# A change to a kernel

A Trainium2 kernel in Tile for eight cores. Each change is traced through the code before it is run; then its result is given, and at the end why.

## The inputs

From the reference program:

~~~python
kernel_name = 'mk_seq_preln_d1_jaxref_r4_17151c'
_drawn_inputs = setup_float32
def setup_float32(seed: int=0):
    np.random.seed(seed)
    _w = jnp.asarray
    def _L0_attn_setup():
        import jax, jax.numpy as jnp
        import numpy as np
        DIM_MODEL = 512
        DQK = 64
        DV = 64
        NUM_HEADS = 32
        NUM_GROUPS = 8
        H_PER_G = NUM_HEADS // NUM_GROUPS
        ROPE_THETA = 10000.0
        RMS_EPS = 1e-06
        def _rope(x):
            d = x.shape[-1]
            s = x.shape[-2]
            inv_freq = 1.0 / ROPE_THETA ** (jnp.arange(0, d, 2, dtype=jnp.float32) / d)
            ang = jnp.arange(s, dtype=jnp.float32)[:, None] * inv_freq[None, :]
            cos, sin = (jnp.cos(ang), jnp.sin(ang))
            x1, x2 = (x[..., :d // 2], x[..., d // 2:])
            return jnp.concatenate([x1 * cos - x2 * sin, x2 * cos + x1 * sin], axis=-1)
        key = jax.random.key(0)
        k1, k2, k3 = jax.random.split(key, 3)
        b, s = (2, 512)
        concat = NUM_HEADS * DQK + NUM_GROUPS * (DQK + DV)
        x = jax.random.normal(k1, (b, s, DIM_MODEL), dtype=jnp.float32)
        w_in = jax.random.normal(k2, (concat, DIM_MODEL), dtype=jnp.float32) * DIM_MODEL ** (-0.5)
        w_out = jax.random.normal(k3, (DIM_MODEL, NUM_HEADS * DV), dtype=jnp.float32) * (NUM_HEADS * DV) ** (-0.5)
        rms_w = jnp.ones((DIM_MODEL,), dtype=jnp.float32)
        return {'x': x, 'w_in': w_in, 'w_out': w_out, 'rms_w': rms_w}
    _L0_attn_in = _L0_attn_setup()
    def _L0_ffn_setup():
        import jax, jax.numpy as jnp
        import numpy as np
        D_MODEL = 512
        D_EXPERT = 2048
        EPS = 1e-08
        def ternary_quant(w):
            scale = jnp.mean(jnp.abs(w)) + EPS
            q = jnp.clip(jnp.round(w / scale), -1.0, 1.0) * scale
            return w + jax.lax.stop_gradient(q - w)
        key = jax.random.key(0)
        k_x, k_up, k_gate, k_down = jax.random.split(key, 4)
        std_in = 1.0 / np.sqrt(D_MODEL)
        std_exp = 1.0 / np.sqrt(D_EXPERT)
        return {'x': jax.random.normal(k_x, (4, 512, D_MODEL), dtype=jnp.float32), 'W_up': jax.random.normal(k_up, (D_EXPERT, D_MODEL), dtype=jnp.float32) * std_in, 'W_gate': jax.random.normal(k_gate, (D_EXPERT, D_MODEL), dtype=jnp.float32) * std_in, 'W_down': jax.random.normal(k_down, (D_MODEL, D_EXPERT), dtype=jnp.float32) * std_exp}
    _L0_ffn_in = _L0_ffn_setup()
    _d = {'L0_attn_x': _L0_attn_in['x'], 'L0_attn_w_in': _L0_attn_in['w_in'], 'L0_attn_w_out': _L0_attn_in['w_out'], 'L0_attn_rms_w': _L0_attn_in['rms_w'], 'L0_ffn_W_up': _L0_ffn_in['W_up'], 'L0_ffn_W_gate': _L0_ffn_in['W_gate'], 'L0_ffn_W_down': _L0_ffn_in['W_down']}
    _x0 = _d['L0_attn_x']
    _d['L0_attn_x'] = jax.random.normal(jax.random.fold_in(jax.random.key(0), 1), (1, 2048, 512), dtype=_x0.dtype)
    del _x0
    return _d
def setup_float32(seed=0):
    import zlib
    import numpy as np
    out = dict(_drawn_inputs(seed))
    spreads = {'L0_attn_rms_w': (1.0, 0.6)}
    factors = {}
    for name, (base, spread) in spreads.items():
        noise = np.random.default_rng([zlib.crc32(name.encode()), seed]).standard_normal(out[name].shape)
        drawn = base * np.exp(spread * noise) if base else spread * noise
        out[name] = jnp.asarray(drawn.astype(out[name].dtype))
    for name, factor in factors.items():
        out[name] = (out[name] * factor).astype(out[name].dtype)
    return out
def setup_inputs():
    return {k: jnp.asarray(v).astype(jnp.bfloat16) for k, v in setup_float32(0).items()}
~~~

## The kernel

This version passes the check below.

~~~python
import numpy as np
from concourse import mybir
import concourse.bass as bass
from concourse.kernels.custom_comms.mesh import tile_mesh_allgather_device, tile_mesh_alltoall_device
F = mybir.ActivationFunctionType
A = mybir.AluOpType
BF = mybir.dt.bfloat16
F32 = mybir.dt.float32
I32 = mybir.dt.int32
X = mybir.AxisListType.X
G = [list(range(8))]
CORES = ("core_a", "core_b", "hbm")
def input_shard_spec():
    return {
        "L0_attn_w_out": (None, CORES),
        "L0_ffn_W_up": (CORES, None),
        "L0_ffn_W_gate": (CORES, None),
        "L0_ffn_W_down": (None, CORES),
    }
def _tables():
    p = np.arange(128) % 64
    b0, b1, i = p // 32, (p // 16) % 2, p % 16
    f = b0 * 16 + i
    inv = 1.0 / 10000.0 ** (2.0 * f / 64.0)
    ang = np.arange(2048, dtype=np.float64)[None, :] * inv[:, None]
    cos = np.cos(ang)
    sin = np.sin(ang) * np.where(b1 == 0, -1.0, 1.0)[:, None]
    rope = np.stack([cos, sin], axis=1).astype(np.float32)
    d = b1 * 32 + b0 * 16 + i
    perm = np.zeros((64, 64), np.float32)
    perm[d[:64], p[:64]] = 1.0
    eye = np.eye(128, dtype=np.float32)
    pq = np.zeros((128, 128), np.float32)
    pq[:64, :64] = perm
    pq[64:, 64:] = perm
    pk = np.eye(128, dtype=np.float32)
    pk[:64, :64] = perm
    k = np.arange(128)[:, None]
    q = np.arange(128)[None, :]
    tri = (q >= k).astype(np.float32)
    misc = np.concatenate([eye, pq, pk, tri], axis=1)
    return rope, misc
def kernel(tc, ins, outs):
    nc = tc.nc
    x = ins["L0_attn_x"][0]
    w_in, w_out, rms = ins["L0_attn_w_in"], ins["L0_attn_w_out"], ins["L0_attn_rms_w"]
    W_up, W_gate, W_down = ins["L0_ffn_W_up"], ins["L0_ffn_W_gate"], ins["L0_ffn_W_down"]
    out = outs[0][0]
    rope_np, misc_np = _tables()
    import ml_dtypes
    rope_d = nc.inline_tensor(rope_np.astype(ml_dtypes.bfloat16), name="rope_tab")
    misc_d = nc.inline_tensor(misc_np.astype(ml_dtypes.bfloat16), name="misc_tab")
    sb = tc.sbuf_pool(name="sb", bufs=1)
    wk = tc.sbuf_pool(name="wk", bufs=2)
    with sb as sb, wk as wk, tc.psum_pool(name="pS", bufs=2) as pS, tc.psum_pool(
        name="pO", bufs=2
    ) as pO, tc.psum_pool(name="pM", bufs=2) as pM:
        woT = sb.tile([128, 8, 2, 512], BF, name="woT")
        x0, y0 = woT[:, 0:4, 0, :], woT[:, 0:4, 1, :]
        ones = sb.tile([128, 128], F32, name="ones")
        nc.vector.memset(ones[:], 1.0)
        warm = sb.tile([128, 1], F32, name="warm")
        nc.scalar.activation(warm[:], ones[:, 0:1], F.Exp)
        for h in range(2):
            eng = nc.scalar if h else nc.sync
            eng.dma_start(
                out=x0[:, 2 * h : 2 * h + 2, :],
                in_=x[256 * h : 256 * h + 256, :].rearrange("(a p) d -> p a d", p=128),
            )
        misc = sb.tile([128, 4, 128], BF, name="misc")
        nc.scalar.dma_start(out=misc[:], in_=misc_d[:, :].rearrange("p (a b) -> p a b", a=4))
        ident, permq, permk, tri = (misc[:, i, :] for i in range(4))
        pid = nc.sync.partition_id()
        xt = sb.tile([128, 2, 512], BF, name="xt")
        wi = sb.tile([128, 3, 512], BF, name="wi")
        rw = sb.tile([128, 4], BF, name="rw")
        nc.sync.dma_start(out=wi[0:64, 2, :], in_=w_in[bass.ds(pid * 64 + 2048, 64), :])
        nc.sync.dma_start(out=wi[64:128, 2, :], in_=w_in[bass.ds(pid * 64 + 2560, 64), :])
        with nc.allow_non_contiguous_dma(reason="512 values"):
            nc.scalar.dma_start(out=rw[:], in_=rms[:].rearrange("(k p) -> p k", p=128))
        nc.sync.dma_start(
            out=wi[:, 0:2, :],
            in_=w_in[bass.ds(pid * 256, 256), :].rearrange("(a p) d -> p a d", p=128),
        )
        for h in range(2):
            nc.sync.dma_start(
                out=xt[64 * h : 64 * h + 64, :, :],
                in_=x.rearrange("(i q) d -> q i d", i=2)[bass.ds(pid * 64 + 512 * h, 64), :, :],
            )
        rope = sb.tile([128, 4, 2, 512], BF, name="rope")
        wu = sb.tile([128, 2, 512], BF, name="wu")
        wg = sb.tile([128, 2, 512], BF, name="wg")
        wd = sb.tile([128, 4, 256], BF, name="wd")
        wo = sb.tile([128, 4, 256], BF, name="wo")
        k2 = sb.tile([128, 8, 128], BF, name="k2")
        vaug = sb.tile([128, 16, 65], BF, name="vaug")
        nc.gpsimd.memset(vaug[:], 1.0)
        st = sb.tile([128, 6, 6], F32, name="st")
        mv = sb.tile([128, 6, 2], F32, name="mv")
        vv = sb.tile([128, 8], F32, name="vv")
        rs = sb.tile([128, 8], F32, name="rs")
        nb = sb.tile([128, 2], F32, name="nb")
        rwf = sb.tile([128, 4], F32, name="rwf")
        xres = sb.tile([128, 2, 512], F32, name="xres")
        xresh = [sb.tile([128, 256], F32, name=f"xresh{i}") for i in range(2)]
        yTo = sb.tile([128, 4, 64, 4], BF, name="yTo")
        yTs = [sb.tile([128, 2, 512, 4], BF, name=f"yT{i}") for i in range(2)]
        def yT(c):
            return yTs[c // 2][:, c % 2, :, :]
        def rsqrt(dst, v, n, p=128, eng=nc.vector):
            h = wk.tile([p, n], I32, tag="rq_h")
            nc.vector.tensor_scalar(h[:], v.bitcast(I32), 1, None, A.arith_shift_right)
            g = wk.tile([p, n], I32, tag="rq_g")
            eng.tensor_scalar(g[:], h[:], -1.0, 1597463007.0, A.mult, A.add)
            cur = g[:].bitcast(F32)
            for it in range(2):
                t = wk.tile([p, n], F32, tag="rq_t")
                if n == 1 and eng is nc.vector:
                    if it == 0:
                        half = wk.tile([p, 1], F32, tag="rq_v")
                        eng.tensor_scalar(half[:], v, -0.5, None, A.mult)
                    eng.scalar_tensor_tensor(t[:], cur, half[:], cur, A.mult, A.mult)
                    nt = wk.tile([p, n], F32, tag="rq_n")
                    o = dst if it == 1 else nt[:]
                    eng.scalar_tensor_tensor(o, t[:], 1.5, cur, A.add, A.mult)
                    cur = o
                    continue
                eng.tensor_tensor(t[:], cur, cur, op=A.mult)
                if eng is nc.vector:
                    eng.scalar_tensor_tensor(t[:], t[:], -0.5, v, A.mult, A.mult)
                else:
                    eng.tensor_tensor(t[:], t[:], v, op=A.mult)
                    eng.tensor_scalar(t[:], t[:], -0.5, 1.5, A.mult, A.add)
                nt = wk.tile([p, n], F32, tag="rq_n")
                o = dst if it == 1 else nt[:]
                if eng is nc.vector:
                    eng.scalar_tensor_tensor(o, t[:], 1.5, cur, A.add, A.mult)
                else:
                    eng.tensor_tensor(o, t[:], cur, op=A.mult)
                cur = o
        def ln_factors(a, b, v, eng):
            for i in range(a, b):
                nc.vector.bn_aggr(mv[:, i, :], st[:, i, :])
            eng.tensor_scalar(vv[:, a:b], mv[:, a:b, 1], 1.0 + 1e-6, 1e-11, A.mult, A.add)
            if v > b:
                eng.tensor_scalar(vv[:, b:v], mv[:, a:b, 1], 1e-5, None, A.add)
            rsqrt(rs[:, a:v], vv[:, a:v], v - a, eng=eng)
        def ln_first():
            for i in range(4):
                nc.vector.bn_stats(st[:, i, :], x0[:, i, :])
            ln_factors(0, 4, 4, nc.vector)
            for i in range(4):
                nc.vector.tensor_scalar(
                    y0[:, i, :], x0[:, i, :], mv[:, i, 0:1], rs[:, i : i + 1], A.subtract, A.mult
                )
            for i in range(4):
                pool, tag = (pM, "mm") if i < 2 else (pO, "O")
                pt = pool.tile([128, 4, 128], BF, tag=tag)
                for k in range(4):
                    nc.tensor.transpose(pt[:, k, :], y0[:, i, 128 * k : 128 * k + 128], ident)
                dst = yT(0)[:, 128 * i : 128 * i + 128, :].rearrange("p t k -> p k t")
                if i % 2:
                    nc.scalar.activation(dst, pt[:], F.Copy)
                else:
                    nc.vector.tensor_copy(dst, pt[:])
            for j in range(2):
                nc.vector.bn_stats(st[:, 4 + j, :], xt[:, j, :])
        inter = []
        def tick():
            if inter:
                inter.pop(0)()
        def own_chain():
            V = nc.vector
            vo, ro = vv[:, 4:8], rs[:, 4:8]
            h = wk.tile([128, 4], I32, tag="oc_h", bufs=1)
            g = wk.tile([128, 4], I32, tag="oc_g", bufs=1)
            t = wk.tile([128, 4], F32, tag="oc_t", bufs=1)
            r = wk.tile([128, 4], F32, tag="oc_r", bufs=1)
            gf = g[:].bitcast(F32)
            def newton(dst, cur):
                return [
                    lambda: V.tensor_tensor(t[:], cur, cur, op=A.mult),
                    lambda: V.scalar_tensor_tensor(t[:], t[:], -0.5, vo, A.mult, A.mult),
                    lambda: V.scalar_tensor_tensor(dst, t[:], 1.5, cur, A.add, A.mult),
                ]
            inter.extend(
                [
                    lambda: V.bn_aggr(mv[:, 4, :], st[:, 4, :]),
                    lambda: V.bn_aggr(mv[:, 5, :], st[:, 5, :]),
                    lambda: V.tensor_scalar(vv[:, 4:6], mv[:, 4:6, 1], 1.0 + 1e-6, 1e-11, A.mult, A.add),
                    lambda: V.tensor_scalar(vv[:, 6:8], mv[:, 4:6, 1], 1e-5, None, A.add),
                    lambda: V.tensor_scalar(h[:], vo.bitcast(I32), 1, None, A.arith_shift_right),
                    lambda: V.tensor_scalar(g[:], h[:], -1.0, 1597463007.0, A.mult, A.add),
                ]
                + newton(r[:], gf)
                + newton(ro, r[:])
                + [lambda: V.scalar_tensor_tensor(nb[:], mv[:, 4:6, 0], -1.0, rs[:, 4:6], A.mult, A.mult)]
            )
        def warm_up(n, pool=pO, tag="O"):
            junk = pool.tile([128, 512], F32, tag=tag)
            for i in range(n):
                nc.tensor.matmul(
                    junk[:], lhsT=ident, rhs=misc[:].rearrange("p a b -> p (a b)"), start=True, stop=True
                )
        gathered = []
        def ln_own(i):
            y = wk.tile([128, 512], BF, tag="y2")
            nc.scalar.activation(
                y[:], xt[:, i, :], F.Identity, bias=nb[:, i : i + 1], scale=rs[:, 4 + i : 5 + i]
            )
            pt = pM.tile([128, 4, 128], BF, tag="mm")
            for k in range(4):
                nc.tensor.transpose(pt[:, k, :], y[:, 128 * k : 128 * k + 128], ident)
            for c in ((1,) if i == 0 else (2, 3)):
                h = 64 * (c % 2)
                gathered.append(
                    nc.scalar.activation(yTo[:, c, :, :].rearrange("p t k -> p k t"), pt[:, :, h : h + 64], F.Copy)
                )
                tile_mesh_allgather_device(
                    tc,
                    yT(c).rearrange("p (r t) k -> p r t k", r=8),
                    yTo[:, c, :, :],
                    "R p t k -> S p R t k",
                    replica_groups=G,
                    stream="y",
                )
        wqT = sb.tile([128, 4, 256], BF, name="wqT")
        wkvT = sb.tile([128, 4, 3, 64], BF, name="wkvT")
        wvT = wkvT[:, :, 2, :]
        def prep_in():
            nc.scalar.activation(rwf[:], rw[:], F.Copy)
            pk = pS.tile([128, 4, 128], BF, tag="S")
            for k in range(4):
                nc.tensor.transpose(pk[:, k, :], wi[:, 2, 128 * k : 128 * k + 128], permk)
            pq = pS.tile([128, 4, 256], BF, tag="S")
            for k in range(4):
                for a in range(2):
                    nc.tensor.transpose(
                        pq[:, k, 128 * a : 128 * a + 128], wi[:, a, 128 * k : 128 * k + 128], permq
                    )
            for k in range(4):
                nc.scalar.activation(
                    wkvT[:, k, 0:3:2, :],
                    pk[:, k, :].rearrange("p (a b) -> p a b", a=2),
                    F.Copy,
                    scale=rwf[:, k : k + 1],
                )
            nc.scalar.activation(wkvT[:, :, 1, :], wkvT[:, :, 0, :], F.Copy)
            def evac_q(ks):
                for k in ks:
                    nc.scalar.activation(wqT[:, k, :], pq[:, k, :], F.Copy, scale=rwf[:, k : k + 1])
            evac_q((0, 1))
            return lambda: evac_q((2, 3))
        def load(t, w):
            nc.sync.dma_start(out=t[:], in_=w[:, :].rearrange("(a p) d -> p a d", p=128))
        nc.sync.dma_start(out=rope[:, 0, :, :], in_=rope_d[:, :, 0:512])
        load(wu, W_up)
        load(wg, W_gate)
        load(wd, W_down)
        for c in range(1, 4):
            nc.sync.dma_start(out=rope[:, c, :, :], in_=rope_d[:, :, 512 * c : 512 * c + 512])
        load(wo, w_out)
        pend = []
        def flush():
            for e in list(pend):
                e.pop(0)()
                if not e:
                    pend.remove(e)
        def drain():
            while pend:
                flush()
        qT = sb.tile([128, 2, 2048], BF, name="qT")
        qS = sb.tile([128, 2, 2048], BF, name="qS")
        swap = [i ^ 16 for i in range(32)]
        def proj(c, m):
            cs = slice(512 * c, 512 * c + 512)
            ps = pM.tile([128, 512], F32, tag="mm")
            for k in range(4):
                w = wkvT[:, k, 0:2, :].rearrange("p a b -> p (a b)") if m == 2 else wqT[:, k, 128 * m : 128 * m + 128]
                nc.tensor.matmul(ps[:], lhsT=w, rhs=yT(c)[:, :, k], start=(k == 0), stop=(k == 3))
            def post():
                raw = wk.tile([128, 512], BF, tag="raw")
                nc.scalar.activation(raw[:], ps[:], F.Copy)
                t1 = wk.tile([128, 512], BF, tag="t1")
                t2 = wk.tile([128, 512], BF, tag="t2")
                on_dve = c == 0 and m == 0
                def rot():
                    sw = wk.tile([128, 512], BF, tag="sw")
                    nc.vector.stream_shuffle(sw[:].bitcast(F32), raw[:].bitcast(F32), swap)
                    tick()
                    nc.vector.tensor_tensor(t1[:], raw[:], rope[:, c, 0, :], op=A.mult)
                    tick()
                    nc.vector.tensor_tensor(t2[:], sw[:], rope[:, c, 1, :], op=A.mult)
                    tick()
                def join():
                    if m == 2:
                        for par in range(2):
                            r = slice(64 * par, 64 * par + 64)
                            v1 = t1[r, :].rearrange("p (a b n) -> p a b n", a=2, b=2)[:, :, par, :]
                            v2 = t2[r, :].rearrange("p (a b n) -> p a b n", a=2, b=2)[:, :, par, :]
                            nc.vector.tensor_tensor(k2[r, 2 * c : 2 * c + 2, :], v1, v2, op=A.add)
                    else:
                        nc.vector.tensor_tensor(qT[:, m, cs], t1[:], t2[:], op=A.add)
                        eng = nc.vector if on_dve else nc.gpsimd
                        eng.tensor_copy(qS[64:128, m, cs], qT[0:64, m, cs])
                        eng.tensor_copy(qS[0:64, m, cs], qT[64:128, m, cs])
                pend.append([rot, join])
            pend.append([post])
            yield 1.05
        def kv(c):
            yield from proj(c, 2)
            yield from vproj(c)
        def vproj(c):
            pv = pM.tile([128, 4, 64], F32, tag="mm")
            for t in range(4):
                for k in range(4):
                    nc.tensor.matmul(
                        pv[:, t, :],
                        lhsT=yT(c)[:, 128 * t : 128 * t + 128, k],
                        rhs=wvT[:, k, :],
                        start=(t == 0 and k == 0),
                        stop=(k == 3),
                        skip_group_check=True,
                    )
            pend.append([lambda: nc.scalar.activation(vaug[:, 4 * c : 4 * c + 4, 0:64], pv[:], F.Copy)])
            yield 0.55
        den = sb.tile([128, 4, 4, 4], F32, name="den")
        NT = (128, 64, 64)
        oT = [[sb.tile([128, 8, n], BF, name=f"oT{i}{p}") for p in range(2)] for i, n in enumerate(NT)]
        oR = [[sb.tile([128, 8, n], BF, name=f"oR{i}{p}") for p in range(2)] for i, n in enumerate(NT)]
        units, groups = [], []
        for c in range(4):
            for hd in range(4):
                u = dict(c=c, hd=hd)
                gs = [[(4 * c, 0, 0), (4 * c + 1, 1, 0), (4 * c + 3, 3, 384)], [(4 * c + 2, 2, 0)]]
                gs += [[(j, 0, 0), (j + 1, 0, 0)] for j in range(0, 4 * c, 2)]
                for i, g in enumerate(gs):
                    groups.append(dict(u=u, g=g, gi=i, first=i == 0, last=i == len(gs) - 1))
                units.append(u)
        osbs = {}
        def row_max(u, ntri, eyef):
            c, hd = u["c"], u["hd"]
            m, hi = hd // 2, hd % 2
            qq = (qS, qT) if hi else (qT, qS)
            nm = wk.tile([128, 4], F32, tag="nm")
            for i in range(4):
                qb = 4 * c + i
                parts = []
                for par in range(2):
                    r = slice(64 * par, 64 * par + 64)
                    pairs = (qb - par) // 2 + 1
                    parts += [(par, r, a, min(a + 4, pairs)) for a in range(0, pairs, 4)]
                pm = wk.tile([128, 4], F32, tag="pm")
                for s_, (par, r, a, b) in enumerate(parts):
                    ps = pM.tile([128, 4, 128], F32, tag="mm")
                    diag = qb % 2 == par and b == qb // 2 + 1
                    nc.tensor.matmul(
                        ps[:, 0 : b - a, :],
                        lhsT=qq[par][r, m, 128 * qb : 128 * qb + 128],
                        rhs=k2[r, a:b, :],
                        start=True,
                        stop=not diag,
                        skip_group_check=True,
                    )
                    if diag:
                        nc.tensor.matmul(
                            ps[:, b - a - 1, :], lhsT=ntri, rhs=ident, start=False, stop=True, skip_group_check=True
                        )
                    nc.vector.tensor_reduce(
                        pm[:, s_ : s_ + 1], ps[:, 0 : b - a, :].rearrange("p a b -> p (a b)"), axis=X, op=A.max
                    )
                nc.vector.tensor_reduce(nm[:, i : i + 1], pm[:, 0 : len(parts)], axis=X, op=A.max)
            nc.vector.tensor_scalar(nm[:], nm[:], -1.0, None, A.mult)
            pt = pM.tile([4, 128], F32, tag="mm")
            nc.tensor.transpose(pt[:], nm[:], eyef)
            nmT = wk.tile([4, 128], F32, tag="nmT")
            nc.vector.tensor_copy(nmT[:], pt[:])
            return nmT
        def scores(G_, exact=None):
            u, c = G_["u"], G_["u"]["c"]
            m, hi = u["hd"] // 2, u["hd"] % 2
            qq = (qS, qT) if hi else (qT, qS)
            S = pS.tile([128, 2, 512], F32, tag="S")
            for j, q0, col in G_["g"]:
                par = j % 2
                r = slice(64 * par, 64 * par + 64)
                nc.tensor.matmul(
                    S[:, par, col : col + 512 - 128 * q0],
                    lhsT=k2[r, j // 2, :],
                    rhs=qq[par][r, m, 512 * c + 128 * q0 : 512 * c + 512],
                    start=(col == 0),
                    stop=exact is None,
                    skip_group_check=True,
                )
                if exact is None:
                    continue
                nmT, ntri, eyef = exact
                for q_ in range(q0, 4):
                    cc = col + 128 * (q_ - q0)
                    o = S[:, par, cc : cc + 128]
                    if j == 4 * c + q_:
                        nc.tensor.matmul(o, lhsT=ident, rhs=ntri, start=False, stop=False, skip_group_check=True)
                    nc.tensor.matmul(
                        o,
                        lhsT=eyef[0:4, q_ : q_ + 1].to_broadcast([4, 128]),
                        rhs=nmT[:],
                        start=False,
                        stop=True,
                        skip_group_check=True,
                    )
            P = wk.tile([128, 2, 512], BF, tag="P", bufs=5)
            G_["P"] = P
            if G_["gi"] == 1:
                nc.scalar.activation(P[:, 0, 0:256], S[:, 0, 0:256], F.Exp, scale=0.125)
            else:
                nc.scalar.activation(P[:], S[:], F.Exp, scale=0.125)
        def masks(G_):
            P = G_["P"]
            if G_["gi"] == 1:
                nc.vector.tensor_tensor(P[:, 0, 0:128], P[:, 0, 0:128], tri, op=A.mult)
            elif G_["gi"] == 0:
                nc.vector.tensor_tensor(
                    P[:, :, 0:128], P[:, :, 0:128], tri.unsqueeze(1).to_broadcast([128, 2, 128]), op=A.mult
                )
                nc.vector.tensor_tensor(P[:, 1, 384:512], P[:, 1, 384:512], tri, op=A.mult)
        def values(G_):
            u, P = G_["u"], G_["P"]
            c, hd = u["c"], u["hd"]
            if G_["first"]:
                O = pO.tile([128, 4, 65], F32, tag="O")
                u["O"] = O
            O = u["O"]
            for j, q0, col in G_["g"]:
                for q_ in range(q0, 4):
                    cc = col + 128 * (q_ - q0)
                    nc.tensor.matmul(
                        O[:, q_, :],
                        lhsT=P[:, j % 2, cc : cc + 128],
                        rhs=vaug[:, j, :],
                        start=(G_["first"] and j == 4 * c and q_ == 0),
                        stop=(G_["last"] and j == G_["g"][-1][0]),
                        skip_group_check=True,
                    )
            if not G_["last"]:
                return
            if hd == 0:
                osb = wk.tile([128, 4, 256], BF, tag="osb")
                osbs[c] = osb
            osb = osbs[c]
            nc.vector.tensor_copy(den[:, c, hd, :], O[:, :, 64])
            rc = wk.tile([128, 4], F32, tag="rc")
            nc.vector.reciprocal(rc[:], den[:, c, hd, :])
            nc.vector.tensor_tensor(
                osb[:, :, 64 * hd : 64 * hd + 64],
                O[:, :, 0:64],
                rc[:].unsqueeze(2).to_broadcast([128, 4, 64]),
                op=A.mult,
            )
        def pair_out(c, p):
            osb = osbs[c]
            T = max(0, c - 1)
            pt = pM.tile([128, 4, 128], BF, tag="mm")
            for i in range(4):
                nc.tensor.transpose(pt[:, i, :], osb[:, i, 128 * p : 128 * p + 128], ident)
            def post():
                h = 64 if c == 1 else 0
                nc.vector.tensor_copy(
                    oT[T][p][:, :, h : h + 64].rearrange("p (a b) t -> p a b t", b=2),
                    pt[:].rearrange("p a (b t) -> p a b t", b=2),
                )
                if c > 0:
                    tile_mesh_alltoall_device(tc, oR[T][p][:], oT[T][p][:], replica_groups=G, stream="a")
            pend.append([post])
            yield 0.3
        ab = sb.tile([128, 3], F32, name="ab")
        abR = sb.tile([128, 8, 3], F32, name="abR")
        ab1 = sb.tile([128, 3], F32, name="ab1")
        thr = sb.tile([128, 2, 3], F32, name="thr")
        sc = sb.tile([128, 3], F32, name="sc")
        scl = sb.tile([128, 2], F32, name="scl")
        wuT = sb.tile([128, 8, 4, 256], BF, name="wuT")
        wgT = sb.tile([128, 8, 4, 256], BF, name="wgT")
        wdT = sb.tile([128, 8, 2, 512], BF, name="wdT")
        def scales(i):
            w = (wu, wg, wd)[i]
            ja = wk.tile([128, 1024], BF, tag="tg", bufs=1)
            nc.scalar.activation(ja[:], w[:].rearrange("p a b -> p (a b)"), F.Abs, accum_out=ab[:, i : i + 1])
            if i == 2:
                tile_mesh_allgather_device(
                    tc, abR[:], ab[:], "R p k -> S p R k", replica_groups=G, stream="w"
                )
        def scales2():
            drain()
            nc.vector.tensor_reduce(ab1[:], abR[:].rearrange("p r k -> p k r"), axis=X, op=A.add)
        def scales3():
            drain()
            ps = pM.tile([128, 3], F32, tag="mm")
            nc.tensor.matmul(ps[:], lhsT=ones[:], rhs=ab1[:], start=True, stop=True)
            nc.vector.tensor_scalar(sc[:], ps[:], 1.0 / (2048 * 512), 1e-8, A.mult, A.add)
            nc.vector.tensor_scalar(thr[:, 0, :], sc[:], 0.5, None, A.mult)
            nc.vector.tensor_scalar(thr[:, 1, :], sc[:], -0.5, None, A.mult)
            nc.vector.tensor_scalar(scl[:, 0:1], sc[:, 0:1], -0.5, None, A.mult)
            nc.vector.tensor_tensor(scl[:, 1:2], sc[:, 1:2], sc[:, 2:3], op=A.mult)
            nc.vector.tensor_tensor(scl[:, 1:2], scl[:, 1:2], scl[:, 0:1], op=A.mult)
        def prep_wo():
            woTo = wk.tile([128, 2, 512], BF, tag="wTo")
            for a in range(2):
                pt = pM.tile([128, 4, 128], BF, tag="mm")
                for m in range(4):
                    nc.tensor.transpose(pt[:, m, :], wo[:, m, 128 * a : 128 * a + 128], ident)
                def post(a=a, pt=pt):
                    nc.vector.tensor_copy(woTo[:, a, :], pt[:].rearrange("p a b -> p (a b)"))
                    if a == 1:
                        tile_mesh_allgather_device(
                            tc, woT[:], woTo[:], "R p a m -> S p R a m", replica_groups=G, stream="w"
                        )
                pend.append([post])
                yield 0.3
        tq = []
        def ternary(i):
            w = (wu, wg, wd)[i]
            g = wk.tile([128, 1024], BF, tag="tg", bufs=1)
            wf = w[:].rearrange("p a b -> p (a b)")
            tq.append(wf)
            return [
                lambda: nc.vector.tensor_scalar(g[:], wf, thr[:, 0, i : i + 1], None, A.is_gt),
                lambda: nc.vector.tensor_scalar(wf, wf, thr[:, 1, i : i + 1], None, A.is_lt),
                lambda: nc.gpsimd.tensor_tensor(wf, wf, g[:], op=A.subtract),
            ]
        def prep_ffn():
            for i, allw in enumerate((wuT, wgT, wdT)):
                pend.append(ternary(i))
                yield -8
                drain()
                dst = wk.tile([128, 1024], BF, tag="wTo")
                for a in range(2):
                    pt = pM.tile([128, 4, 128], BF, tag="mm")
                    for k in range(4):
                        s_ = 512 * a + 128 * k if i < 2 else 256 * k + 128 * a
                        nc.tensor.transpose(pt[:, k, :], tq[i][:, s_ : s_ + 128], ident)
                    def post(a=a, pt=pt, dst=dst, i=i, allw=allw):
                        if i < 2:
                            d = dst[:].rearrange("p (k e) -> p k e", k=4)
                            nc.vector.tensor_copy(d[:, :, 128 * a : 128 * a + 128], pt[:])
                        else:
                            d = dst[:].rearrange("p (a m) -> p a m", a=2)
                            nc.vector.tensor_copy(d[:, a, :], pt[:].rearrange("p a b -> p (a b)"))
                        if a == 1:
                            pat = "R p k e -> S p R k e"
                            tile_mesh_allgather_device(tc, allw[:], d, pat, replica_groups=G, stream="w")
                    pend.append([post])
                    yield 0.3
        gat = [
            yTs[0][:].rearrange("p a t k -> p (a t k)").rearrange("p (r d) -> p r d", r=8),
            yTs[1][:, 0].rearrange("p t k -> p (t k)").rearrange("p (r d) -> p r d", r=8),
            yTs[1][:, 1].rearrange("p t k -> p (t k)").rearrange("p (r d) -> p r d", r=8),
        ]
        WD = (512, 256, 256)
        x1s = [sb.tile([128, w], F32, name=f"x1_{i}") for i, w in enumerate(WD)]
        y2Ts = [sb.tile([128, 4, n], BF, name=f"y2T{i}") for i, n in enumerate(NT)]
        xress = [xres[:, 0, :], xresh[0][:], xresh[1][:]]
        def residual():
            def part(i):
                nc.vector.tensor_scalar(
                    xres[:, i, :], xt[:, i, :], mv[:, 4 + i, 0:1], rs[:, 6 + i : 7 + i], A.subtract, A.mult
                )
                nc.gpsimd.tensor_tensor(xres[:, i, :], xres[:, i, :], xt[:, i, :], op=A.add)
            def split():
                for i in range(2):
                    for h in range(2):
                        nc.gpsimd.tensor_copy(
                            xresh[i][64 * h : 64 * h + 64, :],
                            xres[64 * i : 64 * i + 64, 1, 256 * h : 256 * h + 256],
                        )
            pend.append([lambda: part(0), lambda: part(1), split])
        def halves(T, dst, lhsT, rhs, i, last):
            n, w = NT[T], WD[T]
            for h in range(128 // n):
                nc.tensor.matmul(
                    dst[n * h : n * h + n, :],
                    lhsT=lhsT,
                    rhs=rhs[:, w * h : w * h + w],
                    start=(i == 0),
                    stop=last,
                    skip_group_check=True,
                )
        def outproj(T, pool=pM, tag="mm"):
            n, w = NT[T], WD[T]
            x1 = x1s[T][:]
            po = pool.tile([128, w], F32, tag=tag)
            for i in range(16):
                halves(T, po, oR[T][i // 8][:, i % 8, :], woT[:, i % 8, i // 8, :], i, i == 15)
                if i == 3 or i == 7 or i == 11:
                    yield w / 487.0
            st2 = wk.tile([128, 2, 6], F32, tag="st2")
            mv2 = wk.tile([128, 2], F32, tag="mv2")
            ve = wk.tile([128, 1], F32, tag="ve")
            r2 = wk.tile([128, 1], F32, tag="r2")
            y2 = wk.tile([128, 512], BF, tag="y2")
            def p1():
                nc.vector.tensor_tensor(x1, po[:], xress[T], op=A.add)
            def p2():
                nc.vector.bn_stats(st2[:, 0, :], x1)
                if T == 0:
                    nc.vector.bn_aggr(mv2[:], st2[:, 0, :])
                else:
                    nc.vector.tensor_copy(st2[0:64, 1, :], st2[64:128, 0, :])
                    nc.vector.tensor_copy(st2[64:128, 1, :], st2[0:64, 0, :])
                    nc.vector.bn_aggr(mv2[:], st2[:])
                nc.vector.tensor_scalar(ve[:], mv2[:, 1:2], 1e-5, None, A.add)
            def p3():
                rsqrt(r2[:], ve[:], 1, eng=nc.vector if T == 2 else nc.gpsimd)
            def p4():
                eng = nc.vector if T == 2 else nc.gpsimd
                eng.tensor_scalar(y2[:, 0:w], x1, mv2[:, 0:1], r2[:], A.subtract, A.mult)
            pend.append([p1, p2, p3, lambda: None, p4])
            yield -12 if T == 0 else -6
            drain()
            pt = pM.tile([128, w], BF, tag="mm")
            for k in range(w // 128):
                nc.tensor.transpose(pt[:, 128 * k : 128 * k + 128], y2[:, 128 * k : 128 * k + 128], ident)
            if T == 0:
                dst, src = y2Ts[T][:], pt[:].rearrange("p (k t) -> p k t", k=4)
            else:
                dst = y2Ts[T][:].rearrange("p (h k) t -> p h k t", h=2)
                src = pt[:].rearrange("p (k h t) -> p h k t", k=2, h=2)
            pend.append([lambda: nc.vector.tensor_copy(dst, src)])
            yield 0.3
        hTs = {}
        def upgate(T, split):
            n = NT[T]
            hT = wk.tile([128, 16, n], BF, tag=f"hT{n}", bufs=1)
            hTs[T] = hT
            drain()
            per = 256 // n
            for g in range(16 // per):
                if split:
                    pair = pS.tile([128, 2, 512], F32, tag="S")
                    pu, pg = pair[:, 0, 0:256], pair[:, 1, 0:256]
                else:
                    bank = pM.tile([128, 2, 256], F32, tag="mm")
                    pu, pg = bank[:, 0, :], bank[:, 1, :]
                for dst, w in ((pu, wuT), (pg, wgT)):
                    for e in range(per):
                        et = per * g + e
                        for k in range(4):
                            nc.tensor.matmul(
                                dst[:, n * e : n * e + n],
                                lhsT=w[:, et // 2, k, 128 * (et % 2) : 128 * (et % 2) + 128],
                                rhs=y2Ts[T][:, k, :],
                                start=(e == 0 and k == 0 and (split or dst is pu)),
                                stop=(k == 3),
                                skip_group_check=True,
                            )
                th = wk.tile([128, 256], F32, tag="th")
                def p1(th=th, pu=pu):
                    nc.scalar.activation(th[:], pu, F.Tanh, scale=scl[:, 0:1])
                def p2(th=th, pu=pu, pg=pg, g=g):
                    uu = wk.tile([128, 256], BF, tag="uu")
                    nc.vector.scalar_tensor_tensor(uu[:], th[:], 1.0, pu, A.add, A.mult)
                    nc.vector.tensor_tensor(
                        hT[:, per * g : per * g + per, :].rearrange("p a b -> p (a b)"), uu[:], pg, op=A.mult
                    )
                pend.append([p1, p2])
                yield 1.05
        def down(T):
            n, w, hT = NT[T], WD[T], hTs[T]
            drain()
            pd = pM.tile([128, w], F32, tag="mm")
            for e in range(16):
                halves(T, pd, hT[:, e, :], wdT[:, e // 2, e % 2, :], e, e == 15)
                if e == 3 or e == 7 or e == 11:
                    yield w / 487.0
            def post():
                x2 = wk.tile([128, 512], BF, tag="x2")
                nc.vector.scalar_tensor_tensor(x2[:, 0:w], pd[:], scl[:, 1:2], x1s[T][:], A.mult, A.add)
                for ps_ in (slice(0, 128),) if T < 2 else (slice(0, 64), slice(64, 128)):
                    tile_mesh_allgather_device(
                        tc, gat[T][ps_], x2[ps_, 0:w], "R p d -> S p R d", replica_groups=G, stream=f"o{ps_.start}"
                    )
                for h in range(2):
                    c, d = (h, 0) if T == 0 else (T + 1, h)
                    nc.sync.dma_start(
                        out=out[512 * c : 512 * c + 512, w * d : w * d + w].rearrange("(r t) d -> t r d", r=8),
                        in_=gat[T][64 * h : 64 * h + 64],
                    )
            pend.append([post])
            yield w / 487.0
        def q(c):
            yield from proj(c, 0)
            yield from proj(c, 1)
        def run(*gens):
            for g in gens:
                for _ in g:
                    while len(pend) > 1:
                        flush()
        def spend(gen, cost):
            for v in gen:
                while len(pend) > 1:
                    flush()
                cost -= max(v, 0.0)
                if cost <= 0:
                    break
        fill = [
            [0, 4, kv(1)],
            [0, 6, q(1)],
            [10, 99, prep_wo()],
            [8, 19, kv(2)],
            [8, 21, q(2)],
            [18, 99, prep_ffn()],
            [24, 43, kv(3)],
            [24, 45, q(3)],
            [30, 99, outproj(0)],
            [36, 99, upgate(0, False)],
            [36, 99, down(0)],
            [54, 99, outproj(1)],
            [56, 99, upgate(1, False)],
            [56, 99, down(1)],
        ]
        n = len(groups)
        def step(i, forced):
            for t in fill:
                if t[0] <= i and (not forced or t[1] <= i):
                    while len(pend) > 1:
                        flush()
                    cost = next(t[2], None)
                    if cost is None:
                        fill.remove(t)
                        return 0.0
                    if cost < 0:
                        for o in fill[fill.index(t) :]:
                            if o is t or o[1] == 99:
                                o[0] = max(o[0], i - cost)
                        return 0.0
                    return cost
            return None
        def rate(i):
            return 0.6 if i < 24 else 1.0
        def fillers(i, credit):
            while credit > 0.5:
                cost = step(i, False)
                if cost is None:
                    return min(credit, 1.0)
                credit -= cost
            return credit
        with tc.manual_schedule(
            engines={mybir.EngineType.PE, mybir.EngineType.Activation, mybir.EngineType.DVE}
        ):
            warm_up(4)
            rest_q = prep_in()
            warm_up(3)
            ln_first()
            rest_q()
            warm_up(4, pM, "mm")
            scales(0)
            own_chain()
            for _ in range(7):
                tick()
            run(proj(0, 2), proj(0, 0), vproj(0))
            drain()
            while inter:
                tick()
            ln_own(0)
            scores(groups[0])
            scores(groups[1])
            run(proj(0, 1))
            ln_own(1)
            drain()
            credit = 0.0
            for i in range(0, n, 2):
                if i == 6:
                    scales(1)
                if i == 10:
                    scales(2)
                if i == 14:
                    scales2()
                if i == 18:
                    scales3()
                if i == 26:
                    residual()
                while step(i, True) is not None:
                    pass
                flush()
                for j in (i + 2, i + 3):
                    if j < n:
                        if groups[j]["first"] and groups[j]["u"]["hd"] == 0:
                            drain()
                        scores(groups[j])
                flush()
                masks(groups[i])
                masks(groups[i + 1])
                credit = fillers(i, credit + 2 * rate(i))
                for j in (i, i + 1):
                    G_ = groups[j]
                    values(G_)
                    if G_["last"] and G_["u"]["hd"] % 2:
                        task = pair_out(G_["u"]["c"], G_["u"]["hd"] // 2)
                        fill.insert(0, [i + 2 if i + 2 < n else i, i + 4, task])
            last = outproj(2, pS, "S")
            rest = (v for t in fill[1:] for v in t[2])
            run(fill[0][2])
            drain()
            next(last)
            next(last)
            spend(rest, 2.0)
            drain()
            for v in last:
                if v < 0:
                    break
            flush()
            spend(rest, 3.0)
            drain()
            warm_up(6)
            run(last)
            run(rest)
            run(upgate(2, True), down(2))
            drain()
        safe = wk.tile([128, 64], F32, tag="safe", bufs=1)
        cnt = wk.tile([128, 1], F32, tag="cnt", bufs=1)
        cntR = wk.tile([128, 8, 1], F32, tag="cntR", bufs=1)
        cnt1 = wk.tile([128, 1], F32, tag="cnt1", bufs=1)
        flag = wk.tile([128, 1], I32, tag="flag", bufs=1)
        dflat = den[:].rearrange("p a b c -> p (a b c)")
        nc.vector.tensor_scalar(safe[:], dflat, 1e26, None, A.is_lt)
        nc.vector.scalar_tensor_tensor(safe[:], dflat, 1e-22, safe[:], A.is_gt, A.mult)
        nc.vector.tensor_reduce(cnt[:], safe[:], axis=X, op=A.add)
        tile_mesh_allgather_device(tc, cntR[:], cnt[:], "R p k -> S p R k", replica_groups=G, stream="f")
        nc.vector.tensor_reduce(cnt1[:], cntR[:].rearrange("p r k -> p (r k)"), axis=X, op=A.add)
        pf = pM.tile([128, 1], F32, tag="mm")
        nc.tensor.matmul(pf[:], lhsT=ones[:], rhs=cnt1[:], start=True, stop=True)
        nc.vector.tensor_scalar(flag[:], pf[:], 65535.5, None, A.is_lt)
        unsafe = nc.values_load(flag[0:1, 0:1], min_val=0, max_val=1)
        with tc.If(unsafe > 0):
            ntri_t = wk.tile([128, 128], BF, tag="ntri", bufs=1)
            nc.vector.tensor_scalar(ntri_t[:], tri, -1.0, 1e30, A.add, A.mult)
            eyef = wk.tile([128, 128], F32, tag="eyef", bufs=1)
            nc.vector.tensor_copy(eyef[:], ident)
            for G_ in groups:
                u = G_["u"]
                if G_["first"]:
                    u["max"] = row_max(u, ntri_t[:], eyef[:])
                scores(G_, (u["max"], ntri_t[:], eyef[:]))
                values(G_)
                if G_["last"] and u["hd"] % 2:
                    run(pair_out(u["c"], u["hd"] // 2))
                    drain()
            for T in range(3):
                run(outproj(T), upgate(T, True), down(T))
                drain()
~~~

## The check

Each version is built for the chip and then run in the instruction-level simulator with its race detector on. The run must end, and the outputs must be finite and agree with the reference within bounds. A version can fail by a data race, a semaphore race, a deadlock, NaN or inf, wrong values, a read of memory that it has not written, or a refusal by the build. The simulator fills memory that was never written with NaN and refuses most reads of bytes that still belong to an earlier tile. Tile gives a tile its slot at its first write; tiles of one tag take their slots in the order in which the code first writes them, while other ready work may be reordered; a deadlock over slots is found when the kernel is built. The race detector takes semaphore waits and drains, with what follows from them, as order. Queue order serves between TensorE's matmuls and transposes, except in the row-tile case below; on another engine it does not order a compute instruction's write after an earlier compute instruction's read, whatever the distance. It also counts as data races, when nothing orders them, two engines on one PSUM bank and 32-partition quadrant, reads included; two matmuls from different row tiles of one tiling mode into one bank and quadrant; and two Pool instructions in which different Q7 cores both read or both write the same 16 partitions, the cores being counted from each operand's start partition. A wait on an engine's compute instruction covers its earlier compute instructions. Most reads of SBUF or PSUM bytes last written under another tensor's name are refused, padding included.

## Change 1, to the kernel above

~~~diff
--- before.py
+++ after.py
@@ -735,7 +735,7 @@
                     return cost
             return None
         def rate(i):
-            return 0.6 if i < 24 else 1.0
+            return 0.6 if i < 24 else 1.0 if i < 54 else 0.8
         def fillers(i, credit):
             while credit > 0.5:
                 cost = step(i, False)
@@ -786,8 +786,8 @@
                         if groups[j]["first"] and groups[j]["u"]["hd"] == 0:
                             drain()
                         scores(groups[j])
+                masks(groups[i])
                 flush()
-                masks(groups[i])
                 masks(groups[i + 1])
                 credit = fillers(i, credit + 2 * rate(i))
                 for j in (i, i + 1):
~~~

### Trace

1. The diff, hunk by hunk.
- `rate(i)` becomes 0.6 below 24, 1.0 from 24 to 53, 0.8 from 54. It feeds only `fillers(i, credit + 2 * rate(i))`, so it moves generator steps among loop trips and into the tail. Affected indirectly, among others: pM tag "mm", pS tag "S", wk tags "y2", "hT64", "th", "uu", "x2".
- `masks(groups[i])` moves ahead of the second `flush()`; `masks(groups[i + 1])` stays behind it. It touches P (tag "P", bufs=5) on the Vector queue and allocates nothing.

2. Loop size. Groups per unit are 2, 4, 6, 8 for c = 0..3, over four heads: 8+16+24+32, so n = 80 and i runs 0, 2, ..., 78. Every unit has an even count, so groups[i] has `gi` 0, 2, 4, 6 and groups[i+1] is odd.

3. Does the moved mask read P before its exp? At i=0, `scores(groups[0])` was issued before the loop; at i=40 and i=78 that group's scores came one trip earlier. Exp precedes the mask in issue, and the multiply reads and rewrites the same P, on which Tile places its waits. `values(groups[i])` still follows both. Closed by `G_["P"] = P`.

4. Can the new Vector order form a cycle under `manual_schedule`? The mask waits only for an exp issued earlier on the Scalar queue, and that exp for matmuls issued earlier still. The P slot needed by groups[i+3] depends on `values` of groups[i-2], issued in an earlier trip. Flushed entries (`rot`, `join`, `post`, p1..p4, p2 of `upgate`) neither touch P nor produce anything the mask needs. No backward edge arises.

5. What does less credit shift? `prep_ffn` yields -8 near 18, 26 and 34, pushing `outproj(0)` to 42. It yields -12 near 44, so the rest waits until 56. Work from there: 0.3 + 8.4 (`upgate(0)`) + 4.2 (`down(0)`) + 0.3 (`pair_out(3,0)`) + 1.6 (`outproj(1)`), about 14.8. At 2.0 per trip that ends near i=68; at 1.6 near i=72. The -6 then lands near 78 or 80 instead of 74. So some or all of `upgate(1)`, all of `down(1)`, and perhaps the end of `outproj(1)` move into `rest`.

6. Is `fill[0]` still `pair_out(3,1)` at the tail? Group 79 closes head 3, and `fill.insert(0, ...)` runs at i=78 after `fillers`, so nothing consumes it. `fill[1:]` holds the leftovers in order. `pair_out(3,0)` goes in at i=62 as [64, 66] and is forced by 66 at the latest.

7. Does the longer `rest` exhaust "mm" (2 slots)? Take the longest case. `spend(rest, 2.0)` resumes `outproj(1)`: its po was read by p1, pt takes a slot, the copy is drained by `upgate(1)`. Each `bank` is read by p1/p2, flushed before two further entries pile up. `spend(rest, 3.0)` can stop inside `down(1)` with pd half accumulated. Then `run(last)` takes one pt in the other slot; its copy needs no later matmul. `run(rest)` finishes pd. At most two live tiles. `outproj(2)` holds "S" instead, and `warm_up(6)` uses "O".

8. Could a half-finished `down(1)` lose its sum? The Trainium skill (PSUM) says a start clears written-bits over a bank and quadrants; pt is a separate tile, and two live tiles share no bank. pd's next matmuls find their bits intact.

9. "hT64" has bufs=1, shared by T=1 and T=2. `upgate(2, True)` writes it only after `run(rest)` has issued every `down(1)` matmul. "y2" has two slots: `outproj(1)`'s transposes precede `outproj(2)`'s p4. `st2`, `mv2`, `ve`, `r2` of T=1 are consumed at the latest through its `drain()`, before its transposes.

10. Does any read precede its writer in `rest`? `y2Ts[1]` is written by the pending copy, which `upgate(1)`'s `drain()` issues before its matmuls. `hTs[1]` is set by `upgate(1)` before `down(1)` starts. `down(1)` drains before reading hT. `gat[1]` overlays `yTs[1][:, 0]`, whose last use, kv(2)/q(2), was forced by 21. Collective order is identical on all cores, being decided in Python.

11. Can `step` spin? Every call advances, removes or delays a generator; 99 is never forced. The changed credit leaves finite leftovers, all run by the time `run(rest)` ends.

12. Weighing: the riskiest new access is pd of `down(1)` left open across `outproj(2)`'s pt, closed by two "mm" slots and by `run(rest)` coming before `upgate(2, True)`. The moved mask is ordered by its P dependency. No fault was found; a pass is expected.

Verdict before the run: it passes the check (chance of passing: 93 in 100).

### Result

The version deadlocked.

~~~text
concourse.bass_interp.DeadlockException: Deadlock detected!
Tile pt_2250 (needed by I-2251, InstMatmult from kernel.py::464) is waiting for a slot of tag 'mm' of pool 'pM' (bufs=2); all of that tag's slots are held by bank_2162, bank_2196.
If the tiles on a line above must be live at the same time, raise bufs= for their tag or give some of them another tag.
Core 0, ins I-2252, InstMatmult from kernel.py::464 deadlocked waiting for instruction I-2251, InstMatmult from kernel.py::464 to start in instruction I-2252
Core 0, ins I-2253, InstMatmult from kernel.py::464 deadlocked waiting for instruction I-2251, InstMatmult from kernel.py::464 to start in instruction I-2253
Core 0, ins I-2257, InstTensorCopy from kernel.py::467 deadlocked waiting for instruction I-2253, InstMatmult from kernel.py::464 to complete in instruction I-2257
Core 0, ins I-2257, InstTensorCopy from kernel.py::467 deadlocked waiting for instruction I-2252, InstMatmult from kernel.py::464 to complete in instruction I-2257
Core 0, ins I-2257, InstTensorCopy from kernel.py::467 deadlocked waiting for instruction I-2251, InstMatmult 
~~~

## Trying a fix

The message says pt_2250, a tile of pair_out, needs an mm slot while bank_2162 and bank_2196 hold both. Each bank is followed by 32 matmuls and th, which fits upgate(1); then come 16 value matmuls, three Vector instructions and rc, so this is pair_out(3, 1) in the tail. step() flushes before advancing, so the rate 0.8 leaves two [p1, p2] entries in pend after trip 78. run() advances its generator before flushing: the transposes I-2251 onward come first, then likely both p1, then copy I-2257, with both p2 behind it on Vector. The transposes need a p2, the copy needs the transposes. The message is cut after I-2257's waits. A repair must issue both p2 before pt; a drain() ahead of run(fill[0][2]) does so and keeps the new rate.

~~~diff
--- before.py
+++ after.py
@@ -799,4 +799,5 @@
             last = outproj(2, pS, "S")
             rest = (v for t in fill[1:] for v in t[2])
+            drain()
             run(fill[0][2])
             drain()
~~~

The drain issues both p1 and both p2 before the first transpose of pt, so both banks are released by instructions that do not depend on pt, and the copy follows. No tile or byte is added. The remaining risk is a later tail fault that this one hid: the leftover upgate(1) and down(1) steps run beside outproj(2). There spend() flushes to one entry after each step, and pd with one pt fills at most two mm slots, so a pass is likely. Chance of passing: 90 in 100.

The patched version passed the check.

The run confirms that the added `drain()` cures this deadlock and that none follows; the patched version was not run on a chip. It keeps the new rate and the moved mask. "A repair must issue both p2 before pt" is too strong: one `p2` frees the one slot that `pt` needs, and on Vector it need only stand before the copy out of `pt`. Flushing while `pend` holds more than one entry before each `next` inside `run` would also issue both `p2` first; that variant was not run.

## Why change 1 failed

Under `tc.manual_schedule` Vector keeps the order in which the code issues its work, so when every slot is held, the read that is to free one must not stand behind a read of the tile waiting for it. Before the change the pacing protected these lines: by the count of `fillers`, the -6 fell at i=70, work resumed at 76, and trip 78 ended with one `upgate(1)` entry pending, so `pt` had a slot.

On a chip. The build stops while the instructions are being ordered, so no program exists and nothing reaches a chip.

The trace in hindsight. Step 7 went wrong: "Each `bank` is read by p1/p2, flushed before two further entries pile up", and "At most two live tiles". Two fresh entries are enough to fill both slots, and the step never placed `pair_out(3, 1)`'s `pt` after them. It began with `spend(rest, 2.0)`, skipping the `run(fill[0][2])` before it, although step 6 had established that this task runs in the tail.

Step 5 had the -6 wait ending near 78 or 80 instead of 74; by the count of `fillers` the -6 falls at i=72 and the wait ends at 78 instead of 76. Spending 2.6 credit at 78 then gives exactly two `upgate` steps. By the same count all of `down(1)` was already in `rest` before the change, so step 5 was wrong to say that the change moves it there. Step 4 denied a backward edge by asking only about the mask and P, not whether a flush puts the new copy before the old `p2`. Step 12's riskiest access, `pd` left open, was not the place. The patched version keeps the moved mask and passes.

To carry over. When a pacing constant in a deferred-work schedule changes, list the pending entries and held slots at each hand-off, and, where no slot is free, check whether each read that could free one waits, through its queue or a dependency, for the next tile. A round-robin flush can put the new tile's reader ahead of the reader that would free its slot.
